# A change to a kernel

A Trainium2 kernel in Tile. Each change is traced through the code before it is run; then its result is given, and at the end why.

## The inputs

From the reference program:

~~~python
kernel_name = 'mk_sandwich_d1_jaxref_r4_4a7449'
_drawn_inputs = setup_inputs
def setup_inputs(seed: int=0):
    np.random.seed(seed)
    _w = jnp.asarray
    def _L0_attn_setup():
        import jax, jax.numpy as jnp
        import numpy as np
        import math
        HIDDEN = 512
        NUM_HEADS = 16
        HEAD_SIZE = HIDDEN // NUM_HEADS
        BATCH = 2
        SEQ = 512
        key = jax.random.key(seed)
        k_x, k_wq, k_bq, k_wo, k_bo = jax.random.split(key, 5)
        scale_in = 1.0 / math.sqrt(HIDDEN)
        return {'x': jax.random.normal(k_x, (BATCH, SEQ, HIDDEN), dtype=jnp.float32), 'Wqkv': jax.random.normal(k_wq, (HIDDEN, 3 * HIDDEN), dtype=jnp.float32) * scale_in, 'bqkv': jax.random.normal(k_bq, (3 * HIDDEN,), dtype=jnp.float32) * 0.01, 'Wo': jax.random.normal(k_wo, (HIDDEN, HIDDEN), dtype=jnp.float32) * scale_in, 'bo': jax.random.normal(k_bo, (HIDDEN,), dtype=jnp.float32) * 0.01}
    _L0_attn_in = _L0_attn_setup()
    def _L0_ffn_setup():
        import jax, jax.numpy as jnp
        import numpy as np
        ZERO_POINT = 128.0
        def _dequant(wq, scale):
            return (wq.astype(jnp.float32) - ZERO_POINT) * scale[:, None]
        key = jax.random.key(seed)
        ks = jax.random.split(key, 7)
        H, I = (512, 2048)
        B, S = (2, 512)
        hidden_state = jax.random.normal(ks[0], (B, S, H), dtype=jnp.float32)
        gate_w = jax.random.randint(ks[1], (I, H), 0, 64, dtype=jnp.int32)
        up_w = jax.random.randint(ks[2], (I, H), 0, 64, dtype=jnp.int32)
        down_w = jax.random.randint(ks[3], (H, I), 0, 64, dtype=jnp.int32)
        gate_scale = jax.random.uniform(ks[4], (I,), dtype=jnp.float32) * 0.02
        up_scale = jax.random.uniform(ks[5], (I,), dtype=jnp.float32) * 0.02
        down_scale = jax.random.uniform(ks[6], (H,), dtype=jnp.float32) * 0.02
        return {'hidden_state': hidden_state, 'gate_w': gate_w, 'gate_scale': gate_scale, 'up_w': up_w, 'up_scale': up_scale, 'down_w': down_w, 'down_scale': down_scale}
    _L0_ffn_in = _L0_ffn_setup()
    _d = {'L0_attn_x': _L0_attn_in['x'], 'L0_attn_Wqkv': _L0_attn_in['Wqkv'], 'L0_attn_bqkv': _L0_attn_in['bqkv'], 'L0_attn_Wo': _L0_attn_in['Wo'], 'L0_attn_bo': _L0_attn_in['bo'], 'L0_ffn_gate_w': _L0_ffn_in['gate_w'], 'L0_ffn_gate_scale': _L0_ffn_in['gate_scale'], 'L0_ffn_up_w': _L0_ffn_in['up_w'], 'L0_ffn_up_scale': _L0_ffn_in['up_scale'], 'L0_ffn_down_w': _L0_ffn_in['down_w'], 'L0_ffn_down_scale': _L0_ffn_in['down_scale']}
    _x0 = _d['L0_attn_x']
    _d['L0_attn_x'] = jax.random.normal(jax.random.fold_in(jax.random.key(seed), 1), (4, 1024, 512), dtype=_x0.dtype)
    del _x0
    return _d
def setup_inputs(seed=0):
    import zlib
    import numpy as np
    out = dict(_drawn_inputs(seed))
    spreads = {}
    factors = {}
    for name, (base, spread) in spreads.items():
        noise = np.random.default_rng([zlib.crc32(name.encode()), seed]).standard_normal(out[name].shape)
        drawn = base * np.exp(spread * noise) if base else spread * noise
        out[name] = jnp.asarray(drawn.astype(out[name].dtype))
    for name, factor in factors.items():
        out[name] = (out[name] * factor).astype(out[name].dtype)
    return out
~~~

## The kernel

This version passes the check below.

~~~python
import math
from contextlib import ExitStack
import concourse.bass as bass
import concourse.tile as tile
from concourse import mybir
from concourse.bass import ts
from concourse.masks import make_identity
from concourse._compat import with_exitstack
F32 = mybir.dt.float32
F32R = mybir.dt.float32r
BF16 = mybir.dt.bfloat16
I32 = mybir.dt.int32
AF = mybir.ActivationFunctionType
ALU = mybir.AluOpType
AX = mybir.AxisListType
P = 128
MASKED = -10000.0
ZERO_POINT = 128.0
EPS = 1e-5
EXACT = 4096.0 - ZERO_POINT
@with_exitstack
def tile_attn_ffn_sandwich(
    ctx: ExitStack,
    tc: tile.TileContext,
    x: bass.AP,
    wqkv: bass.AP,
    bqkv: bass.AP,
    wo: bass.AP,
    bo: bass.AP,
    gate_wt: bass.AP,
    gate_s: bass.AP,
    up_wt: bass.AP,
    up_s: bass.AP,
    down_wt: bass.AP,
    down_s: bass.AP,
    out: bass.AP,
):
    nc = tc.nc
    B, S, H = x.shape
    I = gate_wt.shape[1]
    HC = H // P
    D = 32
    HPB = P // D
    NJ = S // P
    NT = B * NJ
    IC = I // P
    GT = 4
    RSQ = 1.0 / math.sqrt(D)
    IB = 256
    pre = {}
    keep = ctx.enter_context(tc.tile_pool(name="keep", bufs=1))
    dram = ctx.enter_context(
        tc.tile_pool(name="between", bufs=1, space=bass.MemoryType.DRAM)
    )
    x2 = dram.tile([B, S, H], F32, tag="x2", name="x2")
    x3 = dram.tile([B, S, H], F32, tag="x3", name="x3")
    ident = keep.tile([P, P], F32, tag="ident", name="ident")
    make_identity(nc, ident)
    minus_half = keep.tile([P, 1], F32, tag="minus_half", name="minus_half")
    nc.gpsimd.memset(minus_half, -0.5)
    def mean_rstd(pool, tiles, name):
        n = len(tiles)
        mv = pool.tile([P, n, 2], F32, tag="mv", name=f"mv_{name}")
        for i, t in enumerate(tiles):
            st = pool.tile([P, 6], F32, tag="st", name=f"st_{name}_{i}")
            nc.vector.bn_stats(st, t)
            nc.vector.bn_aggr(mv[:, i, :], st)
        rs = pool.tile([P, n], F32, tag="rs", name=f"rs_{name}")
        nc.gpsimd.tensor_scalar_add(rs, mv[:, :, 1], EPS)
        nc.gpsimd.tensor_tensor(
            mv[:, :, 1], rs, minus_half.to_broadcast((P, n)), ALU.pow
        )
        return mv
    def normalized(dst, src, mv, i):
        nc.vector.tensor_scalar(
            dst, src, mv[:, i, 0:1], mv[:, i, 1:2], ALU.subtract, ALU.mult
        )
    def turned_load(dst, src):
        for k in range(4):
            nc.sync.dma_start(
                dst[k * 32 : (k + 1) * 32].rearrange("i c (a r) -> i c a r", r=32),
                src.rearrange("(a i) (c k r) -> k i c a r", i=32, k=4, r=32)[k],
            )
    def weight_blocks(k):
        return (
            gate_wt.rearrange("(c p) i -> p c i", p=P)[:, :, ts(k, IB)],
            up_wt.rearrange("(c p) i -> p c i", p=P)[:, :, ts(k, IB)],
            down_wt.rearrange("(k p) h -> p k h", p=P)[:, ts(k, IB // P), :],
        )
    with ExitStack() as actx:
        pctx = actx.enter_context(ExitStack())
        wproj = pctx.enter_context(tc.tile_pool(name="a_proj", bufs=1))
        pxn = pctx.enter_context(tc.tile_pool(name="a_xn", bufs=3))
        def right(name, bufs):
            return actx.enter_context(tc.tile_pool(name=name, bufs=bufs, side="right"))
        e1, e2, e3, p4 = right("a_e1", 1), right("a_e2", 2), right("a_e3", 3), right("a_4", 4)
        cpool = right("a_w", 1)
        p1, p2, p3 = right("a_1", 1), right("a_2", 2), right("a_3", 3)
        ppt = right("a_pt", 3)
        ps_st = actx.enter_context(
            tc.tile_pool(name="a_st", bufs=1, space=bass.MemoryType.PSUM)
        )
        ps_big = actx.enter_context(
            tc.tile_pool(name="a_big", bufs=2, space=bass.MemoryType.PSUM)
        )
        ps_acc = actx.enter_context(
            tc.tile_pool(name="a_acc", bufs=1, space=bass.MemoryType.PSUM)
        )
        ps_own = actx.enter_context(
            tc.tile_pool(name="a_own", bufs=1, space=bass.MemoryType.PSUM)
        )
        wsrc = wqkv.rearrange("(c p) n -> p c n", p=P)
        w_in = {}
        def load_w(hb, parts):
            for which in parts:
                t = wproj.tile([P, HC, P], F32, tag=f"w{which}{hb}", name=f"w{which}{hb}")
                o = which * H + hb * P
                nc.scalar.dma_start(t, wsrc[:, :, o : o + P])
                w_in[which, hb] = t
        wo_sb = cpool.tile([P, HC, H], F32, tag="wo", name="wo_sb")
        b_sb = cpool.tile([P, 3 * HC], F32, tag="b_in", name="b_sb")
        bo_sb = e1.tile([P, H], F32, tag="bo", name="bo_sb")
        nc.scalar.dma_start(b_sb, bqkv)
        load_w(0, range(2))
        rest = [lambda: load_w(0, [2])]
        for hb in range(1, HC):
            rest += [lambda hb=hb, k=k: load_w(hb, [k]) for k in range(3)]
        rest += [
            lambda: nc.scalar.dma_start(wo_sb, wo.rearrange("(c p) n -> p c n", p=P)),
            lambda: nc.scalar.dma_start(bo_sb, bo.to_broadcast((P, H))),
        ]
        bq_sb = cpool.tile([P, HC], F32, tag="bq", name="bq_sb")
        nc.vector.tensor_scalar_mul(bq_sb, b_sb[:, :HC], RSQ)
        ident_bf = cpool.tile([P, P], BF16, tag="ident_bf", name="ident_bf")
        nc.vector.tensor_copy(ident_bf, ident)
        bound = cpool.tile([P, P], F32, tag="bound", name="bound")
        nc.gpsimd.memset(bound, 3.0e38)
        nc.gpsimd.affine_select(
            out=bound, in_=bound, compare_op=ALU.is_ge, fill=MASKED, base=0,
            pattern=[[-1, P]], channel_multiplier=1,
        )
        zero = cpool.tile([P, 1], F32, tag="zero", name="zero")
        nc.gpsimd.memset(zero, 0.0)
        masked = cpool.tile([P, 1], F32, tag="masked", name="masked")
        nc.gpsimd.memset(masked, MASKED)
        ones = cpool.tile([P, D], F32, tag="ones", name="ones")
        nc.gpsimd.memset(ones, 1.0)
        ones_bf = cpool.tile([P, P], BF16, tag="ones_bf", name="ones_bf")
        nc.gpsimd.memset(ones_bf, 1.0)
        sel = cpool.tile([P, P], BF16, tag="sel", name="sel")
        nc.gpsimd.memset(sel, 0.0)
        for h in range(HPB):
            nc.gpsimd.memset(sel[h * D : h * D + 3, h * D : (h + 1) * D], 1.0)
        behind = e1.tile([P, S], F32, tag="behind", name="behind")
        nc.gpsimd.iota(
            behind, pattern=[[-1, S]], base=S - 1, channel_multiplier=0,
            allow_small_or_imprecise_dtypes=True,
        )
        vl = e1.tile([P, S + 1], F32, tag="vl", name="vl")
        nc.gpsimd.memset(vl[:, S : S + 1], 0.0)
        least = [
            cpool.tile([P, 4, HPB], F32, tag=f"least{g}", name=f"least{g}")
            for g in range(S // 512)
        ]
        for g, t in enumerate(least):
            nc.gpsimd.memset(t, -MASKED)
        nc.gpsimd.affine_select(
            out=least[-1], in_=least[-1], compare_op=ALU.is_gt, fill=3.0e38,
            base=4 * P - 1, pattern=[[-P, 4], [0, HPB]], channel_multiplier=-1,
        )
        left = cpool.tile([P, 4, HPB, D], F32, tag="left", name="left")
        nc.gpsimd.memset(left, 0.0)
        upper = left.bitcast(BF16)[:, :, :, 1::2]
        blocks = [
            src[r * P : (r + 1) * P, k * 512 : (k + 1) * 512]
            for src in (gate_wt, up_wt, down_wt)
            for r in range(src.shape[0] // P)
            for k in range(src.shape[1] // 512)
        ]
        fits = keep.tile([1, 1], I32, tag="fits", name="fits")
        greatest = keep.tile([P, len(blocks)], F32, tag="greatest", name="greatest")
        v_turned = dram.tile([B, HC, 2, P, 512], F32, tag="v_turned", name="v_turned")
        actx.enter_context(
            tc.manual_schedule(
                engines={
                    mybir.EngineType.PE, mybir.EngineType.Activation,
                    mybir.EngineType.DVE, mybir.EngineType.Pool, mybir.EngineType.SP,
                }
            )
        )
        G = S // 512
        steps = [(b, hb, g) for b in range(B) for hb in range(HC) for g in range(G)]
        at = {}
        n_periods = 0
        for step in steps:
            at[step] = n_periods
            n_periods += 4 * (step[2] + 1)
        direct = steps[-2:]
        WAIT = 1
        LEAD = 12
        state = {"p": -LEAD}
        begun = []
        def begin(ahead, f):
            begun.append((state["p"] + ahead, f))
        def begin_due():
            for t, f in [w for w in begun if w[0] <= state["p"]]:
                begun.remove((t, f))
                f()
        later = []
        def beside(shape, name, dtype=F32):
            state["banks"] = state.get("banks", 0) + 1
            first = state.get("first", False) and not state.get("last")
            state["first"] = False
            pool, tag = (ps_own, "own") if first else (ps_big, "big")
            return pool.tile(shape, dtype, tag=tag, name=name)
        def by_columns(out, pairs):
            for c, (lhsT, rhs) in enumerate(pairs):
                for k in range(P // D):
                    nc.tensor.matmul(
                        out[k * D : (k + 1) * D, :],
                        lhsT=lhsT[:, k * D : (k + 1) * D],
                        rhs=rhs,
                        start=(c == 0),
                        stop=(c == len(pairs) - 1),
                    )
        def maxima(step, jj, k, halves, alone=False):
            b, hb, g = step
            if ("nm", step) not in state:
                state["nm", step] = e3.tile(
                    [P, 2, 4, HPB], F32, tag="nm", name=f"nm_{b}_{hb}_{g}"
                )
            nm = state["nm", step]
            qT, kT = state["q", b, hb], state["k", b, hb]
            j = 4 * g + jj
            n = min((j + 1) * P - 512 * k, 512)
            for u in halves:
                pool, tag = (ps_st, "st") if alone and u else (ps_big, "big")
                sc = pool.tile(
                    [P, 2, 512], F32, tag=tag,
                    name=f"sc_{b}_{hb}_{j}_{k}_{u}",
                )
                for h in (2 * u, 2 * u + 1):
                    nc.tensor.matmul(
                        sc[:, h % 2, :n],
                        lhsT=qT[h * D : (h + 1) * D, ts(j, P)],
                        rhs=kT[h * D : (h + 1) * D, 512 * k : 512 * k + n],
                        start=True,
                        stop=True,
                    )
                if k == g:
                    nc.vector.tensor_tensor(
                        sc[:, :, n - P : n], sc[:, :, n - P : n],
                        bound.unsqueeze(1).to_broadcast((P, 2, P)), ALU.min,
                    )
                nc.vector.tensor_reduce(
                    nm[:, k, jj, 2 * u : 2 * u + 2], sc[:, :, :n], AX.X, ALU.max, negate=True
                )
        def shift_parts(step):
            g = step[2]
            nm = state["nm", step]
            m = nm[:, 0]
            if g:
                nc.vector.tensor_tensor(m, m, nm[:, 1], ALU.min)
            nc.vector.tensor_tensor(left[:, :, :, 0], m, least[g], ALU.min)
            for k in range(2):
                nc.vector.tensor_tensor(
                    left[:, :, :, k + 1], left[:, :, :, k], upper[:, :, :, k], ALU.subtract
                )
        def shift_rows(step):
            b, hb, g = step
            pm = beside([P, 4, P], f"pm_{b}_{hb}_{g}", BF16)
            for jj in range(4):
                nc.tensor.transpose(
                    pm[:, jj, :], upper[:, jj].rearrange("p h d -> p (h d)"), ident_bf
                )
            mT = p2.tile([P, 512], BF16, tag="mT", name=f"mT_{b}_{hb}_{g}")
            nc.scalar.copy(mT, pm.rearrange("p j n -> p (j n)"))
            state["mT", step] = mT
        def masked_part(step):
            b, hb, g = step
            mT = state["mT", step]
            pb = beside([P, 512], f"pb_{b}_{hb}_{g}")
            nc.tensor.matmul(pb, lhsT=sel, rhs=mT, start=True, stop=True)
            t1 = e2.tile([P, 512], F32, tag="t1", name=f"t1_{b}_{hb}_{g}")
            nc.scalar.activation(t1, pb, AF.Exp, bias=masked)
            t2 = e2.tile([P, 512], F32, tag="t2", name=f"t2_{b}_{hb}_{g}")
            def counts():
                if g == G - 1:
                    nc.gpsimd.memset(t1[:, 511:512], 0.0)
                nc.gpsimd.tensor_tensor(t2, behind[:, ts(g, 512)], t1, ALU.mult)
            def sums():
                nc.gpsimd.tensor_tensor(t1, t1, vl[:, 512 * g + 1 : 512 * g + 513], ALU.mult)
            def shared():
                sums()
                emitted["shared", step] = state["p"]
            later[:0] = (counts, shared)
            state["extra", step] = t1, t2
        def weights(step, c, halves):
            b, hb, g = step
            qT, kT, mT = state["q", b, hb], state["k", b, hb], state["mT", step]
            q0 = max(c * P, 512 * g)
            n = 512 * (g + 1) - q0
            st = {}
            for u in halves:
                pool, tag = (ps_big, "big") if u and len(halves) > 1 else (ps_st, "st")
                st[u] = pool.tile([P, 2, 512], F32, tag=tag, name=f"st_{b}_{hb}_{g}_{c}_{u}")
            heads = [h for u in halves for h in (2 * u, 2 * u + 1)]
            for h in heads:
                nc.tensor.matmul(
                    st[h // 2][:, h % 2, :n],
                    lhsT=ones_bf[h * D : h * D + 3, :],
                    rhs=mT[h * D : h * D + 3, 512 - n :],
                    start=True,
                    stop=False,
                )
            for h in heads:
                nc.tensor.matmul(
                    st[h // 2][:, h % 2, :n],
                    lhsT=kT[h * D : (h + 1) * D, ts(c, P)],
                    rhs=qT[h * D : (h + 1) * D, q0 : q0 + n],
                    start=False,
                    stop=True,
                )
            if ("pT", step, c) not in state:
                to_sum = c == 0
                state["pT", step, c] = (e2 if to_sum else ppt).tile(
                    [P, HPB, 512], F32, tag="sum" if to_sum else "pT", name=f"pT_{b}_{hb}_{g}_{c}"
                )
                if to_sum:
                    state["sum", step] = state["pT", step, c]
            for u in halves:
                pT = state["pT", step, c][:, 2 * u : 2 * u + 2, :]
                nc.scalar.activation(pT[:, :, :n], st[u][:, :, :n], AF.Exp)
                if c >= 4 * g:
                    nc.gpsimd.affine_select(
                        out=pT[:, :, :P], in_=pT[:, :, :P], compare_op=ALU.is_ge, fill=0.0,
                        base=0, pattern=[[0, 2], [1, P]], channel_multiplier=-1,
                    )
        def width(step, c):
            return 512 * (step[2] + 1) - max(c * P, 512 * step[2])
        def values(step, c):
            b, hb, g = step
            v, pT, n = state["vt", b, hb], state["pT", step, c], width(step, c)
            if c == 0:
                state["po"] = ps_acc.tile([P, 512], F32, tag="po", name=f"po_{b}_{hb}_{g}")
            if step in direct:
                if c == 0:
                    state["pd"] = ps_own.tile([P, 512], F32, tag="own", name=f"pd_{b}_{hb}_{g}")
                sums(state["pd"], pT, n, c == 0, c == 4 * g + 3)
            for h in range(HPB):
                nc.tensor.matmul(
                    state["po"][h * D : (h + 1) * D, 512 - n :],
                    lhsT=v[:, c, h * D : (h + 1) * D],
                    rhs=pT[:, h, :n],
                    start=(c == 0),
                    stop=(c == 4 * g + 3),
                )
        def sums(pd, pT, n, start=True, stop=True):
            for h in range(HPB):
                nc.tensor.matmul(
                    pd[h * D : (h + 1) * D, 512 - n :],
                    lhsT=ones,
                    rhs=pT[:, h, :n],
                    start=start,
                    stop=stop,
                )
        def add_up(step, c, wide):
            if c == 0 or c == 4 * step[2] + 3 or step in direct or wide != (c <= 4 * step[2]):
                return
            n = width(step, c)
            for k in range(0, HPB, 2):
                total, pT = (t[:, k : k + 2] for t in (state["sum", step], state["pT", step, c]))
                if wide:
                    nc.gpsimd.dma_start(total, pT, accum_op=ALU.add)
                else:
                    nc.gpsimd.tensor_tensor(
                        total[:, :, 512 - n :], total[:, :, 512 - n :], pT[:, :, :n], ALU.add
                    )
        def finish(step):
            b, hb, g = step
            if g == 0:
                state["o", b, hb] = (p2 if hb < HC - 1 else p1).tile(
                    [P, S], F32, tag=f"o{hb}", name=f"o_{b}_{hb}"
                )
            o = state["o", b, hb]
            t1, t2 = state.pop(("extra", step))
            assert ("shared", step) in emitted
            if step == steps[-1]:
                def quarter(k):
                    q, p, s = t1[:, ts(k, P)], o[:, ts(4 * g + k, P)], t2[:, ts(k, P)]
                    nc.vector.tensor_tensor(s, state["pd"][:, ts(k, P)], s, ALU.add)
                    nc.vector.reciprocal(s, s)
                    nc.vector.tensor_tensor(q, state["po"][:, ts(k, P)], q, ALU.add)
                    nc.vector.tensor_tensor(p, q, s, ALU.mult)
                quarter(0)
                for k in range(1, 4):
                    state["quarter", b, 4 * g + k - 1] = lambda k=k: quarter(k)
                return
            nc.vector.tensor_tensor(t1, state["po"], t1, ALU.add)
            state["quotients", step] = t1, t2
            if step in direct:
                quotients(step)
        def quotients(step):
            b, hb, g = step
            o = state["o", b, hb]
            t1, t2 = state.pop(("quotients", step))
            if step in direct:
                pd = state["pd"]
            else:
                pd = beside([P, 512], f"pd_{b}_{hb}_{g}")
                sums(pd, state.pop(("sum", step)), 512, True, False)
                sums(pd, state["pT", step, 4 * g + 3], P, False, True)
            nc.vector.tensor_tensor(t2, pd, t2, ALU.add)
            def divide(k):
                if k < 4:
                    nc.vector.reciprocal(t2[:, ts(k, P)], t2[:, ts(k, P)])
                if k > 0:
                    q = ts(k - 1, P)
                    nc.gpsimd.tensor_tensor(
                        o[:, ts(4 * g + k - 1, P)], t1[:, q], t2[:, q], ALU.mult
                    )
            for k in range(5):
                later.append(lambda k=k: divide(k))
        def ln_load(b, j):
            xr = e3.tile([P, H], F32, tag="xr", name=f"xr_{b}_{j}")
            nc.sync.dma_start(xr, x[b, j * P : (j + 1) * P, :])
            state["xr", b, j] = xr
        def ln_stats(b, j):
            state["mv", b, j] = mean_rstd(p4, [state["xr", b, j]], f"a{b}_{j}")
        def ln_norm(b, j):
            xn = e2.tile([P, H], F32, tag="xn", name=f"xn_{b}_{j}")
            normalized(xn, state.pop(("xr", b, j)), state.pop(("mv", b, j)), 0)
            state["xn", b, j] = xn
        def ln_turn(b, j):
            half, i = divmod(j, NJ // 2)
            if i == 0:
                state["xnT", b, half] = pxn.tile(
                    [P, HC, S // 2], F32, tag="xnT", name=f"xnT_{b}_{half}"
                )
            xn = state.pop(("xn", b, j))
            pt = beside([P, HC, P], f"xt_{b}_{j}")
            for c in range(HC):
                nc.tensor.transpose(pt[:, c, :], xn[:, ts(c, P)], ident)
            nc.scalar.copy(state["xnT", b, half][:, :, ts(i, P)], pt)
        def project(b, hb, which, q):
            xnT = state["xnT", b, q // 2]
            name = "qkv"[which], b, hb
            if name not in state:
                state[name] = (p3 if which < 2 else p1).tile(
                    [P, S], F32, tag=f"in{which}", name=f"in_{b}_{hb}_{which}"
                )
            pq = beside([P, 256], f"pq_{b}_{hb}_{which}_{q}")
            by_columns(
                pq, [(w_in[which, hb][:, c, :], xnT[:, c, ts(q % 2, 256)]) for c in range(HC)]
            )
            t = state[name][:, ts(q, 256)]
            if which == 0:
                nc.scalar.activation(t, pq, AF.Identity, bias=bq_sb[:, hb : hb + 1], scale=RSQ)
            else:
                bias = b_sb[:, which * HC + hb : which * HC + hb + 1]
                nc.scalar.activation(t, pq, AF.Identity, bias=bias)
        def turn_v(b, hb, half):
            if half == 0:
                state["vt", b, hb] = p2.tile([P, NJ, P], F32, tag="vt", name=f"vt_{b}_{hb}")
            vt = state["vt", b, hb][:, 4 * half : 4 * half + 4, :]
            nc.vector.transpose(
                vt, state["v", b, hb][:, ts(half, 512)].rearrange("p (c n) -> p c n", n=P)
            )
            kept = v_turned[b, hb, half]
            def back():
                for k in range(4):
                    nc.sync.dma_start(
                        vt[k * D : (k + 1) * D].rearrange("i c (h d) -> i c h d", d=D),
                        kept.rearrange("(h i) (c k d) -> k i c h d", i=D, k=4, d=D)[k],
                    )
            begin(1, lambda: nc.sync.dma_start(kept.rearrange("p (c n) -> p c n", n=P), vt))
            begin(2, back)
        def later_v(b, hb):
            nc.vector.tensor_tensor_scan(
                vl[:, S - 1 :: -1], state.pop(("v", b, hb))[:, ::-1],
                zero.to_broadcast((P, S)), 0.0, ALU.add, ALU.add,
            )
        def project_out(b, j, half):
            if half == 0:
                state.pop("keep_rows", lambda: None)()
                xo = e2.tile([P, H], F32, tag="xo", name=f"xo_{b}_{j}")
                nc.sync.dma_start(xo, x[b, j * P : (j + 1) * P, :])
                state["y"] = e2.tile([P, H], F32, tag="y", name=f"y_{b}_{j}"), xo
            y, xo = state["y"]
            py = beside([P, 256], f"py_{b}_{j}_{half}")
            by_columns(
                py, [(state["o", b, c][:, ts(j, P)], wo_sb[:, c, ts(half, 256)]) for c in range(HC)]
            )
            nc.vector.tensor_tensor(y[:, ts(half, 256)], py, bo_sb[:, ts(half, 256)], ALU.add)
            if half == 0 and ("quarter", b, j) in state:
                state.pop(("quarter", b, j))()
            if half == 1:
                if ("ymv", b, j - 1) in state:
                    store_out(b, j - 1)
                state["rows at", b, j] = state["p"]
                state["ymv", b, j] = mean_rstd(p4, [y], f"o{b}_{j}"), y, xo
        def store_out(b, j):
            mv, y, xo = state.pop(("ymv", b, j))
            normalized(y, y, mv, 0)
            nc.gpsimd.tensor_tensor(xo, xo, y, ALU.add)
            def keep_rows():
                if state.pop(("kept", b, j), None):
                    nc.sync.dma_start(x2[b, j * P : (j + 1) * P, :], xo)
            state["kept", b, j] = True
            state["keep_rows"] = keep_rows
            if state["p"] < n_periods - 2:
                begin(1, keep_rows)
            else:
                keep_rows()
        def look_load(n):
            if n < len(blocks):
                state["look", n] = e1.tile([P, 512], I32, tag="look", name=f"look_{n}")
                nc.sync.dma_start(state["look", n], blocks[n])
        def look(n):
            nc.vector.tensor_reduce(
                greatest[:, n : n + 1], state.pop(("look", n)), AX.X, ALU.max,
                apply_absolute_value=True,
            )
            begin(1, lambda: look_load(n + 1))
        def load_raw(k, what, place):
            shape = [P, IB // P, H] if what == "d" else [P, HC, IB]
            t = pre["stage"].tile(shape, I32, tag=f"raw_{place}", name=f"raw_{what}{k}")
            nc.sync.dma_start(t, weight_blocks(k)["gud".index(what)])
            return t
        def ffn_begin():
            pctx.close()
            pool = ctx.enter_context(tc.tile_pool(name="pre", bufs=1))
            tiles = {
                "gs": [P, IC], "us": [P, IC], "ds": [P, H], "rows": [P, GT, H],
                "hi": [P, HC, GT * P], "lo": [P, HC, GT * P],
                "g": [P, HC, IB], "u": [P, HC, IB], "d": [P, IB // P, H],
            }
            for k, shape in tiles.items():
                dtype = F32 if k in ("gs", "us", "ds", "rows") else F32R
                pre[k] = pool.tile(shape, dtype, tag=f"pre_{k}", name=f"pre_{k}")
            pre["stage"] = ctx.enter_context(tc.tile_pool(name="pre_raw", bufs=1))
            for i in range(GT):
                nc.sync.dma_start(pre["rows"][:, i, :], x2[0, i * P : (i + 1) * P, :])
            pre["raw"] = [load_raw(0, "g", 0), load_raw(0, "u", 1)]
            nc.sync.dma_start(pre["gs"], gate_s)
            nc.sync.dma_start(pre["us"], up_s)
            nc.sync.dma_start(pre["ds"], down_s.to_broadcast((P, H)))
        def ffn_stage(i):
            if i < GT:
                state["mv2", i] = mean_rstd(p4, [pre["rows"][:, i, :]], f"f{i}")
            if i > 1:
                xn = state.pop(("xn2", i - 2))
                pt = beside([P, HC, P], f"xt2_{i - 2}")
                for c in range(HC):
                    nc.tensor.transpose(pt[:, c, :], xn[:, ts(c, P)], ident)
                hi, lo = (pre[k][:, :, ts(i - 2, P)] for k in ("hi", "lo"))
                nc.scalar.copy(hi, pt)
                nc.vector.tensor_tensor(lo, pt, hi, ALU.subtract)
            if 0 < i <= GT:
                xn = e2.tile([P, H], F32, tag="xn", name=f"xn2_{i - 1}")
                normalized(xn, pre["rows"][:, i - 1, :], state.pop(("mv2", i - 1)), 0)
                state["xn2", i - 1] = xn
            if i < 3:
                k = "gud"[i]
                nc.vector.tensor_scalar_add(pre[k], pre["raw"].pop(0), -ZERO_POINT)
                pre["raw"].append(load_raw(*((0, "d", 0), (1, "u", 1), (1, "g", 0))[i]))
            if i == 3:
                pre["raw"].reverse()
        def check_weights():
            pf = beside([P, P], "pf")
            most = p4.tile([P, 1], F32, tag="most", name="most")
            nc.vector.tensor_reduce(most, greatest, AX.X, ALU.max)
            nc.tensor.transpose(pf[:1, :], most, ident)
            top = p4.tile([1, 1], F32, tag="top", name="top")
            nc.vector.tensor_reduce(top, pf[:1, :], AX.X, ALU.max)
            nc.vector.tensor_scalar(fits, top, EXACT, None, ALU.is_le)
        FULL = 1.75
        lanes = {k: [] for k in ("qk", "v", "out")}
        whole = {k: [] for k in ("rows", "ln", "turn", "scan")}
        emitted = {}
        def put(lane, cost, due, ready, f, *args):
            lane.append((cost, due, ready, f, args))
        def count(what):
            emitted[what] = emitted.get(what, 0) + 1
        def in_piece(b, hb, which, q):
            project(b, hb, which, q)
            count(("v" if which == 2 else "qk", b, hb))
        def ln_stage(b, j):
            if j < NJ:
                ln_load(b, j)
            if 0 <= j - 1 < NJ:
                ln_stats(b, j - 1)
            if 0 <= j - 2 < NJ:
                ln_norm(b, j - 2)
            if 0 <= j - 3 < NJ:
                ln_turn(b, j - 3)
            count(("ln", b))
        def normed(b, q):
            return emitted.get(("ln", b), 0) >= NJ // 2 * (q // 2 + 1) + 3
        def turn_piece(b, hb, half):
            turn_v(b, hb, half)
            if half:
                free = emitted.get(("shared", steps[steps.index((b, hb, 0)) - 1]), -99) + 2
                put(whole["scan"], 0, at[b, hb, 0] - 1, lambda p: p >= free, later_v, b, hb)
        NQ = S // 256
        for b in range(B):
            here, after = at[b, 0, 0], at[b, 0, 0] + n_periods // B
            for j in range(NJ + 3):
                put(whole["ln"], 0, here - 24,
                    lambda p, b=b, j=j, t=here - 46: p >= t and (
                        j - 3 < NJ // 2 or b == 0 or emitted.get(("v", b - 1, HC - 1), 0) >= 2
                    ),
                    ln_stage, b, j)
            for hb in range(HC):
                i = at[b, hb, 0]
                for q in range(NQ):
                    for which in range(2):
                        put(lanes["qk"], FULL, i - LEAD - 1 + (4 if q >= NQ // 2 else 0),
                            lambda p, b=b, i=i, q=q: p >= i - 24 and normed(b, q),
                            in_piece, b, hb, which, q)
                early = 2 if (b, hb) == (B - 1, HC - 1) else 0
                for q in range(NQ):
                    put(lanes["v"], FULL, i - 5 - 2 * early,
                        lambda p, b=b, i=i - early, q=q: p >= i - 11 and normed(b, q),
                        in_piece, b, hb, 2, q)
                for half in range(2):
                    put(whole["turn"], 0, i - 2,
                        lambda p, b=b, hb=hb, half=half, n=NQ // 2 * (half + 1):
                            emitted.get(("v", b, hb), 0) >= n
                            and (not half or at[b, hb, 0] == 0
                                 or ("shared", steps[steps.index((b, hb, 0)) - 1]) in emitted),
                        turn_piece, b, hb, half)
            for j in range(NJ):
                for half in range(2):
                    due = after + 39
                    put(lanes["out"], FULL, min(due, n_periods - 1 if j < 4 else n_periods + 9),
                        lambda p, t=after - 4 + WAIT if j < 4 else after + 4 + WAIT: p >= t,
                        project_out, b, j, half)
            put(lanes["out"], 0.1, due + 1,
                lambda p, b=b: state.get(("rows at", b, NJ - 1), p) < p, store_out, b, NJ - 1)
        def heads(of, p):
            return sorted(
                (lane[0][1], k) for k, lane in of.items() if lane and lane[0][2](p)
            )
        def piece(lane):
            cost, due, ready, f, args = lane.pop(0)
            f(*args)
            return cost
        spare = [0.0]
        def rate(p):
            may = sorted(w[:2][::-1] for lane in lanes.values() for w in lane if w[2](p))
            got = total = 0.0
            for due, cost in may:
                total += cost
                got = max(got, total / max(due + 1 - p, 1))
            if p < at[1, 0, 0] - 4:
                return got
            left = sum(w[0] for lane in lanes.values() for w in lane if w[1] < n_periods)
            return max(got, left / max(n_periods - p, 1))
        def fill(p, most):
            while most > 0:
                ahead = heads(lanes, p)
                if not ahead:
                    spare[0] = min(spare[0], FULL)
                    return
                due, k = ahead[0]
                if spare[0] < lanes[k][0][0] / 2 and due > p:
                    return
                spare[0] -= piece(lanes[k])
                state["filled"] = p
                most -= 1
        def fill_whole(p):
            ahead = sorted(heads(whole, p), key=lambda h: h[1] not in ("rows", "scan"))
            banks = state.get("banks", 0)
            if ahead:
                piece(whole[ahead[0][1]])
            return state.get("banks", 0) > banks
        while emitted.get(("ln", 0)) != NJ + 3:
            piece(whole["ln"])
            if emitted["ln", 0] >= NJ:
                rest.pop(0)()
            turned = emitted["ln", 0] - 3
            if turned > 0 and turned % 2 == 0:
                for _ in range(2):
                    piece(lanes["qk"])
        assert emitted["qk", 0, 0] == 2 * NQ
        units = []
        for step in steps:
            g = step[2]
            units += [(step, jj, 0) for jj in range(4) if g]
            units += [(step, jj, g) for jj in (3, 2, 1, 0)]
        tiles = [(step, c) for step in steps for c in range(4 * (step[2] + 1))]
        ends = {at[step] + 4 * (step[2] + 1) + WAIT: step for step in steps[:-2]}
        looks = iter(range(len(blocks)))
        look_load(0)
        for p in range(-LEAD, n_periods + 1):
            unit = units[p + LEAD] if p + LEAD < len(units) else None
            now = tiles[p] if 0 <= p < n_periods else None
            before = tiles[p - 1] if p >= 1 else None
            spare[0] = max(spare[0], -FULL / 2) + rate(p)
            if rest:
                rest.pop(0)()
            state["last"] = bool(before) and before[0] in direct
            state["p"] = p
            begin_due()
            if before:
                add_up(*before, wide=True)
            for u in range(2):
                state["first"] = True
                if now and (unit or u == 0):
                    weights(*now, [u] if unit else range(2))
                if unit and now:
                    maxima(*unit, [1 - u])
                elif unit and u == 0:
                    maxima(*unit, range(2), alone=True)
                if before and u == 1:
                    add_up(*before, wide=False)
                if later:
                    later.pop(0)()
                if u == 1 and p in ends:
                    quotients(ends[p])
                if u == 0:
                    narrow = unit and now and now[1] - 4 * now[0][2] > 1
                    if before and not narrow:
                        values(*before)
                        if before[1] == 4 * before[0][2] + 3:
                            finish(before[0])
                    if not fill_whole(p) and (
                        not now or now[1] - 4 * now[0][2] > 1 or spare[0] > 1.5 * FULL
                    ):
                        fill(p, 1)
                if narrow and u == (state.get("filled") == p):
                    values(*before)
                    narrow = False
            if unit and unit[1:] == (0, unit[0][2]):
                shift_parts(unit[0])
                put(whole["rows"], 0, p, lambda q, p=p: q > p + 1, shift_rows, unit[0])
            if now and now[1] == 1:
                put(whole["rows"], 0, p + 1, lambda q, p=p: q > p, masked_part, now[0])
            if p < 0 and state.get("filled") != p:
                spare[0] = max(spare[0], FULL / 2)
            if unit and now and now[1] - 4 * now[0][2] > 1 and state.get("filled") != p:
                spare[0] = max(spare[0], FULL / 2)
            fill(p, 9)
            if p >= 0 and p % 3 == 0:
                n = next(looks, None)
                if n is not None:
                    look(n)
            if p > at[B - 1, HC - 1, 0] - LEAD and not pre and not (lanes["qk"] or lanes["v"]):
                ffn_begin()
                for i in range(GT + 2):
                    put(whole["ln"], 0, n_periods, lambda q, t=p + 3 + i: q >= t, ffn_stage, i)
                put(whole["ln"], 0, n_periods, lambda q: True, check_weights)
        for k in ("rows", "ln", "turn", "scan"):
            assert not whole[k], (k, len(whole[k]))
        while later:
            later.pop(0)()
        assert next(looks, None) is None and pre
        state["p"] = n_periods + 9
        begin_due()
        while lanes["out"]:
            piece(lanes["out"])
        assert not begun
        assert not any(lanes.values()), lanes
    def ffn(exact):
        MM = F32R if exact else F32
        with ExitStack() as fctx:
            fctx.enter_context(
                tc.manual_schedule(
                    engines={
                        mybir.EngineType.PE, mybir.EngineType.Activation,
                        mybir.EngineType.DVE, mybir.EngineType.Pool,
                    }
                )
            )
            def pool(name, bufs, **kw):
                return fctx.enter_context(
                    tc.tile_pool(name=name, bufs=bufs, reuse_waits="tile", **kw)
                )
            wpool = pool("f_w", 1)
            p1 = pool("f_1", 1)
            p3 = pool("f_3", 3)
            p2 = pool("f_2", 2)
            p4 = pool("f_4", 4)
            spool = pool("f_stage", 3)
            e1 = pool("f_e", 1)
            ps_acc = pool("f_acc", 1, space=bass.MemoryType.PSUM)
            ps_gu = pool("f_gu", 4, space=bass.MemoryType.PSUM)
            gs_sb, us_sb, ds_sb = pre["gs"], pre["us"], pre["ds"]
            gw, uw, dw = [], [], []
            def load_blocks(k):
                shapes = [P, HC, IB], [P, HC, IB], [P, IB // P, H]
                given = (pre["raw"] if k == 1 else [None] * 2) + [None]
                for blocks, what, src, shape, raw in zip(
                    (gw, uw, dw), "gud", weight_blocks(k), shapes, given
                ):
                    if raw is None:
                        raw = spool.tile(shape, I32, tag="raw", name=f"raw_{what}{k}")
                        nc.sync.dma_start(raw, src)
                    w = wpool.tile(shape, MM, tag=f"{what}{k}", name=f"{what}{k}")
                    nc.vector.tensor_scalar_add(w, raw, -ZERO_POINT)
                    blocks.append(w)
            rows, means, xns, normed = {}, {}, {}, {}
            def load_rows(t0):
                b, j = divmod(t0, NJ)
                t = pre["rows"]
                if t0 // GT % 2:
                    t = p1.tile([P, GT, H], F32, tag="x2", name=f"x2_{t0}")
                rows[t0] = [t[:, i, :] for i in range(GT)]
                for i, row in enumerate(rows[t0]):
                    nc.sync.dma_start(row, x2[b, (j + i) * P : (j + i + 1) * P, :])
            def layernorm_means(t0, tiles):
                mv = mean_rstd(p4, [rows[t0][i] for i in tiles], f"f{t0 + tiles[0]}")
                for k, i in enumerate(tiles):
                    means[t0 + i] = mv, k
            def layernorm_tile(t0, i):
                if i == 0:
                    if exact and t0 // GT % 2 == 0:
                        normed[t0] = [pre["hi"], pre["lo"]]
                    else:
                        normed[t0] = [
                            (p1 if exact else p2).tile(
                                [P, HC, GT * P], MM, tag=f"xnT2{k}", name=f"xnT2{k}_{t0}"
                            )
                            for k in range(1 + exact)
                        ]
                xn = p2.tile([P, H], F32, tag="xn2", name=f"xn2_{t0 + i}")
                normalized(xn, rows[t0][i], *means[t0 + i])
                b, j = divmod(t0 + i, NJ)
                kept = x3[b, j * P : (j + 1) * P, :]
                nc.sync.dma_start(kept, xn)
                xr = p2.tile([P, HC, P], F32, tag="xr2", name=f"xr2_{t0 + i}")
                turned_load(xr, kept)
                xns[t0 + i] = xr
            def layernorm_turn(t0, i):
                xr = xns.pop(t0 + i)
                pt = e1.tile([P, HC, P], F32, tag="pt2", name=f"xt2_{t0 + i}")
                nc.vector.transpose(pt, xr)
                parts = [t[:, :, ts(i, P)] for t in normed[t0]]
                nc.scalar.copy(parts[0], pt)
                if exact:
                    nc.vector.tensor_tensor(parts[1], pt, parts[0], ALU.subtract)
            def gate_up(t0, i):
                pg = ps_gu.tile([P, 512], F32, tag="gu", name=f"pg_{t0}_{i}")
                pu = ps_gu.tile([P, 512], F32, tag="gu", name=f"pu_{t0}_{i}")
                xnT = normed[t0]
                for dst, w in ((pg, gw), (pu, uw)):
                    for c in range(HC):
                        for k, part in enumerate(xnT):
                            nc.tensor.matmul(
                                dst,
                                lhsT=w[i * P // IB][:, c, ts(i % (IB // P), P)],
                                rhs=part[:, c, :],
                                start=(c == 0 and k == 0),
                                stop=(c == HC - 1 and k == len(xnT) - 1),
                            )
                s = p2.tile([P, 512], F32, tag="s", name=f"s_{t0}_{i}")
                nc.scalar.activation(s, pg, AF.Silu, scale=gs_sb[:, i : i + 1])
                h = (p2 if exact else p3).tile([P, 512], F32, tag="h", name=f"h_{t0}_{i}")
                nc.vector.scalar_tensor_tensor(
                    h, pu, us_sb[:, i : i + 1], s, ALU.mult, ALU.mult
                )
                if not exact:
                    return [h]
                parts = [
                    p3.tile([P, 512], F32R, tag=f"h{k}", name=f"h{k}_{t0}_{i}")
                    for k in range(2)
                ]
                nc.scalar.copy(parts[0], h)
                nc.vector.tensor_tensor(parts[1], h, parts[0], ALU.subtract)
                return parts
            acc = {}
            def down(t0, i, h, tiles=range(GT)):
                if i == 0:
                    acc[t0] = [
                        ps_acc.tile([P, H], F32, tag=f"acc{t}", name=f"acc_{t0}_{t}")
                        for t in range(GT)
                    ]
                for t in tiles:
                    for k, part in enumerate(h):
                        nc.tensor.matmul(
                            acc[t0][t],
                            lhsT=part[:, ts(t, P)],
                            rhs=dw[i * P // IB][:, i % (IB // P), :],
                            start=(i == 0 and k == 0),
                            stop=(i == IC - 1 and k == len(h) - 1),
                        )
            def empty(t0, i):
                if i == 0:
                    out_y[t0] = e1.tile([P, GT, H], F32, tag="y2", name=f"y2_{t0}"), {}
                nc.vector.tensor_tensor(out_y[t0][0][:, i, :], acc[t0][i], ds_sb, ALU.mult)
            def measure(t0, i):
                y, mv = out_y[t0]
                mv[i] = mean_rstd(p4, [y[:, i, :]], f"y{t0 + i}")
            def store(t0, i, last=False):
                y, mv = out_y[t0]
                b, j = divmod(t0 + i, NJ)
                normalized(y[:, i, :], y[:, i, :], mv[i], 0)
                add = nc.vector if last else nc.gpsimd
                add.tensor_tensor(y[:, i, :], y[:, i, :], rows[t0][i], ALU.add)
                nc.sync.dma_start(out[b, j * P : (j + 1) * P, :], y[:, i, :])
            out_y = {}
            if exact:
                for blocks, k in (gw, "g"), (uw, "u"), (dw, "d"):
                    blocks.append(pre[k])
                rows[0] = [pre["rows"][:, i, :] for i in range(GT)]
                normed[0] = [pre["hi"], pre["lo"]]
            else:
                load_rows(0)
                layernorm_means(0, range(GT))
                for i in range(GT):
                    layernorm_tile(0, i)
                    layernorm_turn(0, i)
                load_blocks(0)
            kept = []
            for t0 in range(0, NT, GT):
                for i in range(IC):
                    kept.append((t0, i, gate_up(t0, i)))
                    if t0 == 0 and i % 2 == 0 and i < IC - 2:
                        load_blocks(i // 2 + 1)
                    was, nxt = t0 - GT, t0 + GT
                    if was >= 0 and 1 <= i <= 2:
                        for t in (2 * i - 2, 2 * i - 1):
                            measure(was, t)
                    if was >= 0 and 2 <= i <= 5:
                        store(was, i - 2)
                    if nxt < NT and i == 5:
                        load_rows(nxt)
                    if nxt < NT and i == 7:
                        layernorm_means(nxt, range(GT))
                    if nxt < NT and 0 <= i - 10 < GT:
                        layernorm_turn(nxt, i - 10)
                    if nxt < NT and 0 <= i - 8 < GT:
                        layernorm_tile(nxt, i - 8)
                    if len(kept) > 1 and (nxt < NT or i < IC - 2):
                        done = kept.pop(0)
                        down(*done)
                        if done[1] == IC - 1:
                            for t in range(GT):
                                empty(done[0], t)
            t0 = NT - GT
            for t in range(GT + 1):
                if t < GT:
                    for step in kept[:-1]:
                        down(*step, [t])
                if t > 0:
                    down(*kept[-1], [t - 1])
                    if t > 1:
                        empty(t0, t - 2)
                        measure(t0, t - 2)
                    if t > 2:
                        store(t0, t - 3)
            empty(t0, GT - 1)
            measure(t0, GT - 1)
            store(t0, GT - 2, last=True)
            store(t0, GT - 1, last=True)
    all_fit = nc.values_load(fits, min_val=0, max_val=1)
    with tc.If(all_fit == 1) as branch:
        ffn(True)
    with branch.Else():
        ffn(False)
def kernel(**inputs):
    import numpy as np
    import concourse.bacc as bacc
    from concourse.bass_utils import run_bass_kernel_spmd
    a = {k: np.asarray(v) for k, v in inputs.items()}
    x = a["L0_attn_x"]
    columns = lambda v: np.ascontiguousarray(v.reshape(-1, P).T)
    row = lambda v: np.ascontiguousarray(v.reshape(1, -1))
    given = {
        "x": x,
        "wqkv": a["L0_attn_Wqkv"],
        "bqkv": columns(a["L0_attn_bqkv"]),
        "wo": a["L0_attn_Wo"],
        "bo": row(a["L0_attn_bo"]),
        "gate_wt": np.ascontiguousarray(a["L0_ffn_gate_w"].T),
        "gate_s": columns(a["L0_ffn_gate_scale"]),
        "up_wt": np.ascontiguousarray(a["L0_ffn_up_w"].T),
        "up_s": columns(a["L0_ffn_up_scale"]),
        "down_wt": np.ascontiguousarray(a["L0_ffn_down_w"].T),
        "down_s": row(a["L0_ffn_down_scale"]),
    }
    nc = bacc.Bacc("TRN2", target_bir_lowering=False, num_devices=1)
    arrays, args = {}, []
    for name, v in given.items():
        v = np.ascontiguousarray(v)
        arrays[f"in_{name}"] = v
        args.append(
            nc.dram_tensor(f"in_{name}", v.shape, mybir.dt.from_np(v.dtype), kind="ExternalInput").ap()
        )
    args.append(nc.dram_tensor("out_0", x.shape, F32, kind="ExternalOutput").ap())
    with tile.TileContext(nc) as tc:
        tile_attn_ffn_sandwich(tc, *args)
    r = run_bass_kernel_spmd(nc, [arrays], core_ids=[0])
    return r.results[0]["out_0"]
~~~

## The check

Each version is built for the chip and then run in the instruction-level simulator with its race detector on. The run must end, and the outputs must be finite and agree with the reference within bounds. A version can fail by a data race, a semaphore race, a deadlock, NaN or inf, wrong values, a read of memory that it has not written, or a refusal by the build. The simulator fills memory that was never written with NaN and refuses most reads of bytes that still belong to an earlier tile. Tile gives a tile its slot at its first write; tiles of one tag take their slots in the order in which the code first writes them, while other ready work may be reordered; a deadlock over slots is found when the kernel is built. The race detector takes semaphore waits and drains, with what follows from them, as order. Queue order serves between TensorE's matmuls and transposes, except in the row-tile case below; on another engine it does not order a compute instruction's write after an earlier compute instruction's read, whatever the distance. It also counts as data races, when nothing orders them, two engines on one PSUM bank and 32-partition quadrant, reads included; two matmuls from different row tiles of one tiling mode into one bank and quadrant; and two Pool instructions in which different Q7 cores both read or both write the same 16 partitions, the cores being counted from each operand's start partition. A wait on an engine's compute instruction covers its earlier compute instructions. Most reads of SBUF or PSUM bytes last written under another tensor's name are refused, padding included.

## Change 1, to the kernel above

~~~diff
--- before.py
+++ after.py
@@ -476,10 +476,17 @@
             begin(1, lambda: nc.sync.dma_start(kept.rearrange("p (c n) -> p c n", n=P), vt))
             begin(2, back)
         def later_v(b, hb):
+            v, n = state.pop(("v", b, hb)), S // 2
             nc.vector.tensor_tensor_scan(
-                vl[:, S - 1 :: -1], state.pop(("v", b, hb))[:, ::-1],
-                zero.to_broadcast((P, S)), 0.0, ALU.add, ALU.add,
+                vl[:, S - 1 : n - 1 : -1], v[:, S - 1 : n - 1 : -1],
+                zero.to_broadcast((P, n)), 0.0, ALU.add, ALU.add,
             )
+            later[:0] = [
+                lambda: nc.vector.tensor_tensor_scan(
+                    vl[:, n - 1 :: -1], v[:, n - 1 :: -1],
+                    zero.to_broadcast((P, n)), vl[:, n : n + 1], ALU.add, ALU.add,
+                )
+            ]
         def project_out(b, j, half):
             if half == 0:
                 state.pop("keep_rows", lambda: None)()
@@ -491,14 +498,27 @@
             by_columns(
                 py, [(state["o", b, c][:, ts(j, P)], wo_sb[:, c, ts(half, 256)]) for c in range(HC)]
             )
-            nc.vector.tensor_tensor(y[:, ts(half, 256)], py, bo_sb[:, ts(half, 256)], ALU.add)
+            if b < B - 1:
+                nc.scalar.copy(y[:, ts(half, 256)], py)
+                if half == 0 and ("sums", b, j - 1) in state:
+                    rows_stats(b, j - 1)
+            else:
+                nc.vector.tensor_tensor(y[:, ts(half, 256)], py, bo_sb[:, ts(half, 256)], ALU.add)
             if half == 0 and ("quarter", b, j) in state:
                 state.pop(("quarter", b, j))()
             if half == 1:
                 if ("ymv", b, j - 1) in state:
                     store_out(b, j - 1)
                 state["rows at", b, j] = state["p"]
-                state["ymv", b, j] = mean_rstd(p4, [y], f"o{b}_{j}"), y, xo
+                if b < B - 1:
+                    nc.gpsimd.tensor_tensor(y, y, bo_sb, ALU.add)
+                    state["sums", b, j] = y, xo
+                else:
+                    state["ymv", b, j] = mean_rstd(p4, [y], f"o{b}_{j}"), y, xo
+        def rows_stats(b, j):
+            y, xo = state.pop(("sums", b, j))
+            state["ymv", b, j] = mean_rstd(p4, [y], f"o{b}_{j}"), y, xo
+            state["rows at", b, j] = state["p"]
         def store_out(b, j):
             mv, y, xo = state.pop(("ymv", b, j))
             normalized(y, y, mv, 0)
@@ -636,6 +656,9 @@
                     put(lanes["out"], FULL, min(due, n_periods - 1 if j < 4 else n_periods + 9),
                         lambda p, t=after - 4 + WAIT if j < 4 else after + 4 + WAIT: p >= t,
                         project_out, b, j, half)
+            if b < B - 1:
+                put(lanes["out"], 0.1, due + 1,
+                    lambda p, b=b: state.get(("rows at", b, NJ - 1), p) < p, rows_stats, b, NJ - 1)
             put(lanes["out"], 0.1, due + 1,
                 lambda p, b=b: state.get(("rows at", b, NJ - 1), p) < p, store_out, b, NJ - 1)
         def heads(of, p):
~~~

### Trace

1. The diff, in order.
 - `later_v`: one 1024-wide scan into `vl` becomes two 512-wide scans. The first is emitted at once. The second goes to the front of `later` and seeds from `vl[:, n : n + 1]`. It touches `vl` and `v` (tag `in2`, pool `a_1`, one slot).
 - `project_out`, batch 0: `nc.scalar.copy` replaces the Vector add that emptied `py`. `rows_stats` of the previous tile is called at half 0.
 - `project_out`, half 1, batch 0: a Pool add of `bo_sb` in place on `y`. Statistics are deferred through `state["sums", b, j]`.
 - `rows_stats`: new, makes `mv` (pool `a_4`, four slots).
 - `lanes["out"]`: one extra entry of cost 0.1 for batch 0.

2. Scan indices. `vl[:, S - 1 : n - 1 : -1]` with S=1024, n=512 names columns 1023 down to 512, 512 of them. `vl[:, n - 1 :: -1]` names 511 down to 0. The seed column 512 is the last column written by the first scan, so the running sum carries on with the same additions. The seed lies outside the second scan's output. All SBUF inputs start at partition 0, so the different-quadrant hang that the Trainium skill describes under "VectorE: DVE Perf Modes" has no subject. That page names `tensor_tensor_scan` with a pointer scalar, so a [P,1] seed is an operand form of this instruction. The same page warns that a scalar just produced on the Vector engine is read stale without a semaphore. Here `vl` is a Tile tensor, and its write-then-read dependency gets that wait.

3. Can a reader of `vl` be emitted between the two scans? Let T be `at[b, hb, 0]`, with 12 periods per head. `masked_part` of the previous head's g=1 step is queued at T-7 and ready at T-6. Its `counts` is popped at T-6 (u=1) and `shared` at T-5 (u=0), so `free` is T-3. The scan then runs in `fill_whole` at T-3 or T-2, at u=0 after that half's pop. The second scan is at the head of `later`, and the next pop is u=1 of the same period. The only other front insertion is `masked_part`, which needs another `fill_whole`. The first reader, `sums` for (b, hb, 0), follows the masked part at T+2 and reads `vl[1:513]`. It comes after both scans. The earlier head's readers were emitted at T-5. The order holds.

4. `in2` has one slot. Could the next head's `project(..., 2, 0)` write `v` first, in `fill(p, 1)` between the two scans? That would make the new tile's Scalar write wait for a read that comes later on Vector, a deadlock if Vector in turn waits for work held behind that write.
 - Next v pieces are ready at T+12-11 = T+1.
 - For the last head of batch 1, `early` is 2, giving T-1, where T belongs to head 2.
 - The scan of head 2: v pieces are due at T-5, and `fill(p, 9)` emits overdue ones. In the slowest case the two turns take T-4 and T-3 and the scan T-2. No `rows` entry becomes ready then: `shift_rows` of (hb,0) is at T-7, of (hb,1) at T+1, masked at T+2. `ln` entries for batch 1 are due at 24, behind the turns of the early heads and finished well before the later ones.
 So the second scan is emitted by T-2, one period ahead of the nearest possible write. This margin is thin, but positive.

5. Does the extra `later` item push a division of `o` past its reader? For (0,3,0), T=36: quotients at 41 u=1, divide 0 at 42 u=0, counts and shared at 42 u=1 and 43 u=0, divides 1 to 4 at 43 u=1 through 45 u=0. `project_out` with j<4 is ready at 45, after the pop. The scan of (1,0) has `free` = 45 and inserts after that same pop, so nothing is pushed. For (0,3,1): quotients at 49 u=1, last divide at 53 u=0, reader from 53 after the pop. The scan is long past.

6. Rings of `y` and `xo` (two slots). At (j, half 0) `y_j` is first written by `nc.scalar.copy`. The older `y_{j-2}` had its last read in `store_out(j-2)` at (j-1, half 1). `xo_{j-2}` is stored by `keep_rows`, popped before the new `xo` load. Then `rows_stats(j-1)` runs, and `store_out(j-1)` at half 1 finds `ymv`. At half 1 of j the second copy is traced before the Pool add, so all 512 columns are written before the add reads them. The add's operands are both SBUF, whole-tile and aligned at partition 0.

7. The Scalar copy reads PSUM fp32 and writes SBUF fp32, legal on that engine. PSUM collisions: `py` is now read by Scalar alone in batch 0, after the matmuls through Tile's dependency, and its slot is released only after the copy. Values: copy then add is the same single fp32 addition.

8. The last tile of batch 0. `project_out(0,7,1)` sets `sums` and `rows at`. The new lane entry waits one period, calls `rows_stats`, and sets `rows at` again. `store_out` then needs another period. The lane is FIFO, so batch 1's pieces, ready at 93, come behind. Dues are 87 and 88, so the end falls near 89, below 96. `("sums", 0, 7)` is taken only here, because j=7 has no successor in batch 0 and batch 1 keys differ.

9. `ffn_begin` reads `x2` rows 0 to 3 of batch 0. Do their stores still precede it? `store_out(j-1)` stays at half 1 of j, the same lane position as before. The 0.1 entry raises `left` and so `rate` by 0.1/(96-p), a few thousandths a period, a tiny speed-up. EDF order is unchanged, so the emission is at most marginally earlier.

10. `mv` ring of four: the deferred statistics are held from half 0 to half 1, shorter than before, and batch 1's `ln_stats` have ended by then. SBUF tiles did not grow.

11. Weighing: the riskiest new access is the second scan's late read of `v` in the single `in2` slot. It is closed by `p >= i - 11` against `free` and the immediate u=1 pop. No fault was met in the other places, and the forecast is that the version passes.

Verdict before the run: it passes the check (chance of passing: 87 in 100).

### Result

The version passed the check.

## Why change 1 passed

A near version deadlocked:

~~~text
DeadlockException: Deadlock detected!
Tile look_15_3298 (needed by I-3299, InstDMACopy from kernel.py::538) is waiting for a slot of tag 'look' of pool 'a_e1' (bufs=1); all of that tag's slots are held by look_14_3129.
Tile in_1_0_2_3162 (needed by I-3180, InstActivation from kernel.py::461) is waiting for a slot of tag 'in2' of pool 'a_1' (bufs=1); all of that tag's slots are held by in_0_3_2_2444.
Tile pm_1_0_0_3198 (needed by I-3199, InstMatmult from kernel.py::273) is waiting for a slot of tag 'own' of pool 'a_own' (bufs=1); all of that tag's slots are held by pq_1_0_2_0_3163.
[cut]
~~~

From that version to this one:

~~~diff
--- before.py
+++ after.py
@@ -477,15 +477,15 @@
             begin(2, back)
         def later_v(b, hb):
-            v, n = state.pop(("v", b, hb)), S // 4
-            def part(k):
-                a, e = k * n, (k + 1) * n
-                nc.vector.tensor_tensor_scan(
-                    vl[:, e - 1 : (a - 1 if a else None) : -1],
-                    v[:, e - 1 : (a - 1 if a else None) : -1],
-                    zero.to_broadcast((P, n)), vl[:, e : e + 1] if k < 3 else 0.0,
-                    ALU.add, ALU.add,
-                )
-            for k in (3, 2, 1, 0):
-                later.append(lambda k=k: part(k))
+            v, n = state.pop(("v", b, hb)), S // 2
+            nc.vector.tensor_tensor_scan(
+                vl[:, S - 1 : n - 1 : -1], v[:, S - 1 : n - 1 : -1],
+                zero.to_broadcast((P, n)), 0.0, ALU.add, ALU.add,
+            )
+            later[:0] = [
+                lambda: nc.vector.tensor_tensor_scan(
+                    vl[:, n - 1 :: -1], v[:, n - 1 :: -1],
+                    zero.to_broadcast((P, n)), vl[:, n : n + 1], ALU.add, ALU.add,
+                )
+            ]
         def project_out(b, j, half):
             if half == 0:
~~~

The weak place is the one `in2` slot. The next head's v projection may take it only after both scans of the old `v` have been emitted. `later[:0]` puts the second scan first, so the `u` = 1 pop of the same period emits it.

The near version used `later.append` for four parts. By the code's counters the scan of (0,3) likely comes at period 38: batch 1's last four `ln` stages and `shift_rows` delay it. Four divisions of (0,2,1) are then still queued, and the next `masked_part` puts `counts` and `shared` in front. The parts start no earlier than 41, `u` = 1.

The ids place `in_1_0_2_3162` between `look_14_3129` (loaded at 40) and `pm_1_0_0_3198` (41). So the Scalar write `I-3180` waits for `in_0_3_2_2444`, whose remaining scans come later on Vector. Vector likely waits for TensorE, which waits for `own`, held by `pq_1_0_2_0_3163`; `look` stalls too.

The rule comes from message and code: under `manual_schedule`, a tile waiting for its tag's one slot is a cycle if the last reader of the tile in that slot is emitted behind work on the reader's own engine that waits for the new tile, directly or through other engines.

In the passing version `shared` also finds both scans done; in the near one it would have read `vl` before them (not run).

On a chip. No chip run of this version is shown, and a pass in the simulator leaves that open.

The trace in hindsight. The forecast was right. Steps 3 and 4 chose the right place, and step 3's "the next pop is u=1 of the same period" decides it.

Step 3's "T-3 or T-2" and step 4's "emitted by T-2" are false for (0,3): likely T+2, 38. Step 4's "finished well before the later ones" is false: `ln` stages 7 to 10 of batch 1 wait for two v pieces of (0,3) and, due at 24, precede its turns.

Step 11's "closed by `p >= i - 11`" is false: that opens at 37. The `qk` pieces, due 35 and 39 against 43, hold the v write to 40.

The pass bears out step 2 on the order between the scans. Step 8's "near 89" is a guess.

The trace also took two batches. `x` is (4, 1024, 512), so `B` is 4 and `n_periods` is 192. Step 9's "0.1/(96-p)" is therefore false: batches 0 to 2 each add an entry, so `left` grows by 0.3 over 192-p until the first is taken. Step 4's "last head of batch 1" is false: `early` is 2 for the last head of batch 3. The new branch that steps 1 and 7 give to batch 0 serves batches 0 to 2, and step 10 leaves out batch 2's `ln_stats`, whose stages are ready from period 50, while batch 0's rows go out.

To carry over. When reads of a single-slot tile are deferred through a shared queue, count what stands or is later inserted ahead of them, and compare the last pop with the first write of the next tile of that tag, for the most delayed head and not only the typical one.
